# A change to a kernel

A Trainium2 kernel in raw Bass. Each change is traced through the code before it is run; then its result is given, and at the end why.

## The inputs

The reference program's inputs, by name, type and shape:

~~~text
x: float32 [3327, 256]
adj: float32 [3327, 3327]
L0_gnn_W: float32 [512, 256]
L0_gnn_a_w: float32 [256]
L0_gnn_a_b: float32 []
L0_gnn_fc_w: float32 [256, 256]
L0_gnn_fc_b: float32 [256]
L0_ffn_router_w: float32 [64, 256]
L0_ffn_w1: float32 [1024, 256]
L0_ffn_b1: float32 [1024]
L0_ffn_w2: float32 [256, 1024]
L0_ffn_b2: float32 [256]
L1_gnn_W_neigh: float32 [256, 256]
L1_gnn_b_neigh: float32 [256]
L1_gnn_W_self: float32 [256, 256]
L1_gnn_b_self: float32 [256]
L1_ffn_Wg: float32 [256, 8]
L1_ffn_bg: float32 [8]
L1_ffn_W1: float32 [8, 256, 1024]
L1_ffn_b1: float32 [8, 1024]
L1_ffn_W2: float32 [8, 512, 256]
L1_ffn_b2: float32 [8, 256]
~~~

## The kernel

This version passes the check below. Parts that the changes do not touch are left out, as marked.

~~~python
# ... lines 1 to 3 stand in the diff
ALU = mybir.AluOpType
ACT = mybir.ActivationFunctionType
AX_X = mybir.AxisListType.X
F32 = mybir.dt.float32
F16 = mybir.dt.float16
BF16 = mybir.dt.bfloat16
I32 = mybir.dt.int32
ds = bass.ds
P = 128
N = 3327
T = -(-N // P)
NP = T * P
D = 256
KD = D // P
EPS = 1e-5
ALPHA = 0.2
FAR = float(2 ** 53)
EDGE_SCALE = float(2 ** 126)
H_SCALE = float(2 ** 11)
P_SCALE = float(2 ** 15)
FULL = float(2 ** 15)
TINY = 1e-18
ROW_BOUND = float(D ** 0.5)
assert T % 2 == 0 and NP - N < P
ROW = D + 2
def wait(eng, sem, value):
    if not (isinstance(value, int) and value <= 0):
        eng.wait_ge(sem, value)
def steps(eng, body, first, last, total, unroll=2):
    assert (last - first) % unroll == 0 and unroll % 2 == 0
    for t in range(first):
        body(t, t % 2)
    with eng.Fori(first, last - unroll + 1, unroll) as i:
        for u in range(unroll):
            body(i + u, (first + u) % 2)
    for t in range(last, total):
        body(t, t % 2)
# ... lines 41 to 54 left out
def settled(eng, passed, *waits):
    for sem, count in waits:
        wait(eng, sem, count)
    eng.sem_inc(passed, 1)
class RowNorm:
    def __init__(self, nc, ctx, make, name, stats):
        sb = lambda n: ctx.enter_context(nc.sbuf_tensor(f"{name}_{n}", [P, T], F32))
# ... lines 62 to 64 left out
        self.chain, self.var_done, self.std_done = (make(f"{name}_{n}") for n in ("chain", "var_done", "std_done"))
    def deviation(self, act):
        act.wait_ge(self.var_done, 1)
        self.nc.scalar.activation(self.std[:, :], self.var[:, :], ACT.Sqrt).then_inc(self.std_done, 1)
    def finish(self, dve):
        v = self.nc.vector
        step = Chain(dve, self.chain)
        even, odd = (lambda n: self.stats[:, :, n]), (lambda n: self.stats[:, :, 3 + n])
        v.tensor_tensor(self.sum[:, :], even(1), odd(1), ALU.add).then_inc(self.chain, 1)
        v.tensor_tensor(self.gap[:, :], even(1), odd(1), ALU.subtract).then_inc(self.chain, 1)
        v.tensor_tensor(self.m2[:, :], even(2), odd(2), ALU.add).then_inc(self.chain, 1)
# ... lines 76 to 79 left out
        v.tensor_scalar(self.var_in[:, :], self.m2[:, :], 1.0 / D, EPS, ALU.mult, ALU.add).then_inc(self.chain, 1)
        step.count = 6
        dve.wait_ge(self.chain, 6)
        v.scalar_tensor_tensor(self.var[:, :], self.gap2[:, :], 0.25, self.var_in[:, :], ALU.mult,
                               ALU.add).then_inc(self.var_done, 1)
        dve.wait_ge(self.std_done, 1)
        step(v.reciprocal(self.rstd[:, :], self.std[:, :]))
    def normalise(self, h, rows, t):
        return self.nc.vector.tensor_scalar(h, rows, self.mean[:, ds(t, 1)], self.rstd[:, ds(t, 1)],
                                            ALU.subtract, ALU.mult)
class Chain:
    def __init__(self, eng, sem):
        self.eng, self.sem, self.count = eng, sem, 0
    def __call__(self, instruction):
        self.count += 1
        instruction.then_inc(self.sem, 1)
        self.eng.wait_ge(self.sem, self.count)
CK = [(c, min(c + 4, T)) for c in range(0, T, 4)]
XG = [(0, 4), (4, 10), (10, 18), (18, T)]
# ... lines 99 to 112 stand in the diff
        probs = [sb(f"probs{u}", [P, NP]) for u in range(2)]
# ... lines 114 to 184 stand in the diff
                        sp.wait_ge(mask_ready, t - 1)
                        sp.dma_start(adjf[u][:, :], adjv[t, :, :]).then_inc(adj_in[u], 16)
                    sp.dma_start(slots[t, :, :, :], blank[:, :].unsqueeze(1).to_broadcast([P, E1, ROW])
                                 ).then_inc(zeroed, 16)
            steps(sp, load, FIRST, LAST, T)
# ... lines 190 to 293 stand in the diff
        def _(dve):
            v = nc.vector
            v.memset(unit[:, :], 1.0).then_inc(unit_set, 1)
            v.memset(big[:, :], FAR).then_inc(pad_set, 1)
            v.memset(blank[:, :], 0.0).then_inc(pad_set, 1)
            for u in range(2):
                v.memset(probs[u][:, N:NP], 0.0).then_inc(pad_set, 1)
            def row_moments(n):
                a, b = XG[n]
                dve.wait_ge(x_in[n], 16)
                for i in range(a, b):
# ... lines 305 to 374 stand in the diff
            def iteration(t, u):
# ... lines 376 to 494 stand in the diff
                                                       (low, G[:, j, 0:D]))):
                        mm = nc.tensor.matmul(acc[u][:, 0:D], left, right, start=(j == 0 and n == 0),
                                              stop=(j == T - 1 and n == 2))
                if g == NG - 1:
                    mm.then_inc(acc_ready, 1)
            def iteration(t, u):
                if live(t):
                    turn(t, u, 0)
                    turn(t, u, 1)
                if live(t - 1):
# ... lines 505 to 540 stand in the diff
F0 = 1024
MF = F0 // P
CH = 2 * P
NCH = NP // CH
AHEAD = 6
E1 = 8
NADJ, NROW, COUNT_AT, TURN_ROWS_AT, ROUTE_AT = 4, 4, 8, 8, 18
F1 = 512
KF = F1 // P
NS = (2 * NP - E1) // P + E1
# ... lines 551 to 558 stand in the diff
        sem = semaphores(nc, ctx)
        X, ident, stats = t["X"], t["ident"], t["stats"]
        norm = RowNorm(nc, ctx, sem, "r0_ln", stats)
        h = sb("r0_h", [P, 2, 2, D])
        hT = [sb(f"r0_hT{u}", [P, KD, CH]) for u in range(4)]
        room = t["W1"][:, :, :, :, :].rearrange("p e k w n -> p (e k w n)")
# ... lines 565 to 575 left out
        G = sb("G", [P, MF, CH])
        Gp = [[sb(f"G_{n}{u}", [P, MF, CH], F16) for n in ("hi", "lo")] for u in range(2)]
        Y, H = t["own"], t["H"]
        spare = H[:, :, :].rearrange("p t n -> p (t n)").bitcast(F32)
        field = lambda n: spare[:, n * T * E0:(n + 1) * T * E0].rearrange("p (t e) -> p t e", t=T)
        unit = sb("unit", [P, P])
# ... lines 582 to 590 left out
        reach, rreach, g_scale = sb("reach", [P, 1]), sb("rreach", [P, 1]), sb("g_scale", [P, 1])
# ... lines 592 to 595 left out
        chosen, earlier = sb("chosen", [P, T, E0], F16), sb("earlier", [P, T, E0], F16)
# ... lines 597 to 600 left out
        ps = lambda n: ctx.enter_context(nc.psum_tensor("c_" + n, [P, 512], F32))
        psT, psH, psY = ([ps(f"{n}{u}") for u in range(2)] for n in ("psT", "psH", "psY"))
        psR = [ps(f"psR{u}") for u in range(2)]
        count_bank = [psR[1], psR[0], psT[0], psT[1]]
        r_in, w1_in, w2_in, c_in = sem("c_r"), sem("c_w1"), sem("c_w2"), sem("c_c")
        h_done, turned, hT_ready, hi_ready, lo_ready = sem("c_h"), sem("c_turned"), sem("c_hT"), sem("c_hi"), sem("c_lo")
        routed, L_taken = sem("c_routed"), sem("c_L")
        unit_set, squared, summed, rooted = sem("c_unit"), sem("c_sq"), sem("c_sum"), sem("c_root")
        scale_chain, w_hi, w_lo = sem("c_scale"), sem("c_whi"), sem("c_wlo")
        hidden, active, G_hi, G_lo = sem("c_hidden"), sem("c_active"), sem("c_Ghi"), sem("c_Glo")
        y_done, y_taken, x_ready, stats_done = sem("c_y"), sem("c_ytaken"), sem("c_x"), sem("c_stats")
# ... lines 612 to 660 left out
        def _(pool):
# ... lines 662 to 664 left out
            def residual(i):
                pool.wait_ge(y_taken, i // 2 + 1)
                nc.gpsimd.tensor_scalar(Y[:, i, :], Y[:, i, :], gate[:, i:i + 1], None, ALU.mult).then_inc(gated, 1)
                pool.wait_ge(gated, i + 1)
                nc.gpsimd.tensor_tensor(X[:, i, :], Y[:, i, :], X[:, i, :], ALU.add).then_inc(x_ready, 1)
# ... lines 670 to 678 left out
        def _(pe):
# ... lines 680 to 747 left out
            def turn_rows(r):
                pe.wait_ge(rows_done, 2 * r + 2)
                wait(pe, rowT_lo, r - 1)
                for k in range(KD):
                    for s in range(2):
                        mm = nc.tensor.transpose(psT[r % 2][:, (2 * k + s) * P:(2 * k + s + 1) * P],
                                                 h[:, r % 2, s, k * P:(k + 1) * P], ident[:, :])
                mm.then_inc(rows_turned, 1)
# ... lines 756 to 799 left out
        def _(act):
# ... lines 801 to 830 left out
            def neighbour_hi(i):
                act.wait_ge(proj_done, i + 1)
                nc.scalar.activation(H[:, i, 0:D], psR[i % 2][:, D:2 * D], ACT.Copy,
                                     scale=1.0 / (ROW_BOUND * H_SCALE)).then_inc(HN_hi, 1)
# ... lines 835 to 842 left out
            def gelu(c, b):
                act.wait_ge(hidden, 4 * c + b + 1)
                wait(act, G_lo, 4 * (c - 1) + b + 1)
                for m in (2 * b, 2 * b + 1):
                    op = nc.scalar.activation(G[:, m, :], psH[b % 2][:, (m % 2) * CH:(m % 2 + 1) * CH], ACT.Gelu,
                                              bias=b1[:, m:m + 1], scale=w1_back[:, :])
# ... lines 849 to 915 left out
            def normalise(q):
                wait(dve, turned, q - 1)
                for s in range(2):
                    norm.normalise(h[:, q % 2, s, :], X[:, 2 * q + s, :], 2 * q + s).then_inc(h_done, 1)
# ... lines 920 to 937 left out
            def row_moments(i):
                dve.wait_ge(x_ready, i + 1)
                v.bn_stats(stats[:, i, :], X[:, i, :]).then_inc(stats_done, 1)
                dve.wait_ge(stats_done, i + 1)
                v.bn_aggr(moments[:, i, :], stats[:, i, :]).then_inc(moments_ready, 1)
# ... lines 943 to 1131 left out
def aggregation_and_experts(nc, t, dram, out):
    with ExitStack() as ctx:
        sb = lambda n, s, d=F32: ctx.enter_context(nc.sbuf_tensor(n, s, d))
        sem = semaphores(nc, ctx)
        X, H, own, ident = t["X"], t["H"], t["own"], t["ident"]
# ... lines 1137 to 1144 left out
        row_stats = [sb(f"row_stats{u}", [P, 6]) for u in range(2)]
# ... lines 1146 to 1149 left out
        hT = sb("hT_r", [P, 2, KD, P])
        places, Wg, bg, descending, region = t["places"], t["Wg"], t["bg"], t["desc1"], t["region"]
        logits, score, rest, place = (sb(n, [P, 2, E1]) for n in ("logits", "score", "rest", "place"))
# ... lines 1153 to 1158 left out
        PS = ctx.enter_context(nc.psum_tensor("PS2", [P, 8, 512], F32))
        acc = [PS[:, u, :] for u in range(2)]
        psT, psC, psR = PS[:, 2, :], PS[:, 3, :], PS[:, 4, :]
        at = [0]
# ... lines 1163 to 1185 left out
        tile_f, expert_f, shift, source_f = (sb(n, [P, NS]) for n in ("tile_f", "expert_f", "shift", "source_f"))
# ... lines 1187 to 1192 left out
        adj_in = t["adj_in"]
        ones_set = sem("d_ones")
        acc_ready, deg_ready, rdeg_ready, out_ready, x_ready = (sem("d_acc"), sem("d_deg"), sem("d_rdeg"), sem("d_out"),
                                                                sem("d_x"))
        stats_done, moments_ready, std_ready, rstd_ready = (sem("d_stats"), sem("d_moments2"), sem("d_std2"),
                                                            sem("d_rstd2"))
        h_ready, h_turned, hT_ready, logits_done = sem("d_h2"), sem("d_h_turned"), sem("d_hT"), sem("d_logits")
# ... lines 1200 to 1205 left out
        x_in = [sem(f"f_x{u}") for u in range(2)]
        stored = [sem(f"f_stored{u}") for u in range(2)]
        lo_ready, taken, place_ready = sem("f_lo"), sem("f_kept"), sem("f_place")
        x_turned, hi_ready, hid_ready, hb_ready, silu_ready, act_ready = (sem("f_xt"), sem("f_xT"), sem("f_h"), sem("f_hb"),
                                                                          sem("f_silu"), sem("f_act"))
        a_turned, actT_ready, y_ready, yw_ready, ys_ready = (sem("f_at"), sem("f_aT"), sem("f_y"), sem("f_yw"), sem("f_ys"))
        weight_waits = sem("f_weight_waits")
        balanced, weighed, bw_ready, store_waits = sem("f_balanced"), sem("f_weighed"), sem("f_bw"), sem("f_store_waits")
        table_chain, total_ready, tables_ready = sem("f_chain"), sem("f_total"), sem("f_tables")
# ... lines 1215 to 1217 left out
        TOTAL = T + 4
# ... lines 1219 to 1228 left out
        def live(i):
            return 0 <= i < T
# ... lines 1231 to 1268 left out
            def deviation(i):
                act.wait_ge(moments_ready, i + 2)
                wait(act, rstd_ready, i // 2)
                nc.scalar.activation(std[:, :], moments[(i // 2) % 2][:, :, 1], ACT.Sqrt, bias=eps[:, :]).then_inc(std_ready, 1)
# ... lines 1273 to 1349 left out
        def _(pe):
# ... lines 1351 to 1363 left out
            def turn_rows(i):
                pe.wait_ge(h_ready, i + 2)
                wait(pe, hT_ready, i // 2)
                for u in range(2):
                    for k in range(KD):
                        mm = nc.tensor.transpose(psT[:, (u * KD + k) * P:(u * KD + k + 1) * P],
                                                 rows[:, row_slot(i), u, 0, k * P:(k + 1) * P], ident[:, :])
                mm.then_inc(h_turned, 1)
# ... lines 1372 to 1418 left out
            def iteration(s, u):
# ... lines 1420 to 1454 left out
        def _(dve):
# ... lines 1456 to 1459 left out
            def residual(i):
                u = i % 2
                dve.wait_ge(acc_ready, i + 1)
                v.tensor_scalar(degree[u][:, :], acc[u][:, D:D + 1], EPS, HN_scale[:, :], ALU.add,
                                ALU.mult).then_inc(deg_ready, 1)
                dve.wait_ge(deg_ready, i + 1)
                v.reciprocal(rdegree[u][:, :], degree[u][:, :]).then_inc(rdeg_ready, 1)
                dve.wait_ge(rdeg_ready, i + 1)
                v.scalar_tensor_tensor(own[:, i, :], acc[u][:, 0:D], rdegree[u][:, :], own[:, i, :], ALU.mult,
                                       ALU.add).then_inc(out_ready, 1)
                dve.wait_ge(out_ready, i + 1)
                v.scalar_tensor_tensor(X[:, i, :], own[:, i, :], 0.0, X[:, i, :], ALU.max, ALU.add).then_inc(x_ready, 1)
# ... lines 1472 to 1480 left out
            def normalise(i):
                m = moments[(i // 2) % 2]
                dve.wait_ge(std_ready, i // 2 + 1)
                v.reciprocal(rstd[:, :], std[:, :]).then_inc(rstd_ready, 1)
                dve.wait_ge(rstd_ready, i // 2 + 1)
                wait(dve, scattered[row_slot(i)], 64 * (i // 2 // NROW))
                for u in range(2):
                    v.tensor_scalar(rows[:, row_slot(i), u, 0, 0:D], X[:, i + u, :], m[:, u, 0:1], rstd[:, u:u + 1],
                                    ALU.subtract, ALU.mult).then_inc(h_ready, 1)
                v.tensor_copy(rows[:, row_slot(i), :, :, D], places[:, i:i + 2, :]).then_inc(token_ready, 1)
            def two_best(i):
                at = i * 5
# ... lines 1493 to 1572 left out
            def iteration(s, u):
# ... lines 1574 to 1621 left out
        def _(pool):
            def load(i):
                if live(i):
                    wait(pool, acc_ready, i - NADJ + 1 if i >= 2 * NADJ else 0)
                    pool.dma_start(adjh[i % NADJ][:, :], adjv[i, :, :]).then_inc(adj_in[i % NADJ], 16)
# ... lines 1627 to 1647 left out
            def store(s, u):
                settled(pool, store_waits, (bw_ready, s + 1), (yw_ready, s + 1))
                nc.gpsimd.tensor_tensor(ys[u][:, :], yw[u][:, :], bw[u][:, :], ALU.add).then_inc(ys_ready, 1)
                settled(pool, store_waits, (ys_ready, s + 1), (place_ready, s + 1))
                if not isinstance(s, int) or s > 0:
                    settled(pool, store_waits, (stored[1 - u], 8 * (s + u)))
                pool.indirect_dma_start(out=out, in_=ys[u][:, :], in_offset=None,
                                        out_offset=bass.IndirectOffsetOnAxis(ap=place_i[u][:, 0:1], axis=0),
                                        compute_op=ALU.add).then_inc(stored[u], 16)
# ... lines 1657 to 1660 left out
def gnn_program(nc, dram, out):
    with ExitStack() as ctx:
        sb = lambda n, s, d=F32: ctx.enter_context(nc.sbuf_tensor(n, s, d))
        t = {"X": sb("X", [P, T, D]), "ident": sb("ident", [P, P]), "stats": sb("stats", [P, T, 6])}
# ... lines 1665 to 1675 left out
        t["adj_in"] = [ctx.enter_context(nc.semaphore(f"adjT_in{u}")) for u in range(NADJ)]
# ... lines 1677 to 1684 left out
def kernel(**inputs):
    import numpy as np
    import concourse.bacc as bacc
    from concourse.bass_utils import run_bass_kernel_spmd
    a = {k: np.asarray(v) for k, v in inputs.items()}
    full = lambda v, shape: np.ascontiguousarray(np.broadcast_to(v, shape))
    flip = lambda v: np.ascontiguousarray(v.T)
    adj = np.pad(a["adj"], ((0, NP - N), (0, NP - N)))
# ... lines 1693 to 1698 stand in the diff
        "ab": full(a["L0_gnn_a_b"].reshape(1, 1), (P, 1)),
        "ident": np.eye(P, dtype=np.float32),
        "fcw": np.ascontiguousarray(a["L0_gnn_fc_w"]),
        "fcb": full(a["L0_gnn_fc_b"], (P, D)),
        "rwT": flip(a["L0_ffn_router_w"]),
        "order0": full(np.arange(E0, 0, -1, dtype=np.float32) / (2 * E0), (P, E0)),
        "tri": np.triu(np.ones((P, P), np.float16), 1),
        "ones": np.ones((P, P), np.float16),
# ... lines 1707 to 1732 left out
    dram = {k: nc.dram_tensor(k + "_dram", v.shape, mybir.dt.from_np(v.dtype), kind="ExternalInput").ap()
            for k, v in arrays.items()}
# ... lines 1735 to 1739 left out
~~~

## The check

Each version is built for the chip and then run in the instruction-level simulator with its race detector on. The run must end, and the outputs must be finite and agree with the reference within bounds. A version can fail by a data race, a semaphore race, a deadlock, NaN or inf, wrong values, a read of memory that it has not written, or a refusal by the build. The simulator fills memory that was never written with NaN and refuses most reads of bytes that still belong to an earlier tile.

## Change 1, to the kernel above

~~~diff
--- before.py
+++ after.py
@@ -1,3 +1,4 @@
+import math
 from contextlib import ExitStack
 import concourse.bass as bass
 from concourse import mybir
@@ -99,14 +100,17 @@
 TG = [(0, 8), (8, 16), (16, 24), (24, T)]
 NG = len(TG)
 NPAIR = T // 2
+LOG_P_SCALE = 15 * math.log(2.0)
+def wide(ap, shape):
+    return ap.unsqueeze(2).to_broadcast(shape)
 def attention(nc, t, dram):
     with ExitStack() as ctx:
         sb = lambda n, s, d=F32: ctx.enter_context(nc.sbuf_tensor(n, s, d))
         sem = semaphores(nc, ctx)
         X, ident, stats = t["X"], t["ident"], t["stats"]
         G = sb("G", [P, T, 2 * D], F16)
-        S1 = sb("S1", [P, T])
         S2row = sb("S2row", [P, NP])
+        S2low = sb("S2low", [P, NP])
         adjf = [sb(f"adjf{u}", [P, NP]) for u in range(2)]
         bias = [sb(f"maskbias{u}", [P, NP], BF16) for u in range(2)]
         score = [sb(f"score{u}", [P, NP]) for u in range(2)]
@@ -114,71 +118,66 @@
         PT = sb("PT", [P, 4, NP], F16)
         PThi = [PT[:, 2 * u, :] for u in range(2)]
         PTlo = [PT[:, 2 * u + 1, :] for u in range(2)]
-        hT_flat = PT[:, :, :].rearrange("p q n -> p (q n)").bitcast(F32)
-        fcwx = sb("fcwx", [P, KD, D + 2])
-        fcw = sb("fcw", [P, KD, D])
-        WT = sb("WT", [P, KD, 2 * D])
+        xT = PT[:, :, :].rearrange("p q n -> p (q n)").bitcast(F32).rearrange("p (t k n) -> p t k n", t=T, k=KD)
+        WT = score[1][:, 0:KD * 2 * D].rearrange("p (k n) -> p k n", k=KD)
+        fcw = score[1][:, KD * 2 * D:KD * 3 * D].rearrange("p (k n) -> p k n", k=KD)
+        raw = sb("raw", [P, 8 * P])
+        fcwx = raw[:, 0:KD * (D + 2)].rearrange("p (k n) -> p k n", k=KD)
+        unit = raw[:, 8 * P - P:8 * P]
         aw = sb("aw", [P, KD])
-        ab = sb("ab", [P, 1])
-        U2b = sb("U2b", [P, KD, P])
-        unit = sb("unit", [P, P])
+        ab, ab_low = sb("ab", [P, 1]), sb("ab_low", [P, 1])
         fsq, fnorm, ffloor, frecip, g_scale, g_back = (sb(n, [P, 1]) for n in ("fsq", "fnorm", "ffloor", "frecip",
                                                                                "g_scale", "g_back"))
-        hbuf = sb("hbuf", [P, 8, D])
-        big = sb("big", [P, 1])
+        row_gain = sb("row_gain", [P, T])
+        S12 = sb("S12", [P, T, 2])
+        S1low = sb("S1low", [P, T])
+        big, spent = sb("big", [P, 1]), sb("spent", [P, 1])
         small = lambda n: [sb(f"{n}{u}", [P, 1]) for u in range(2)]
-        rowmax, shifted, leaky, straight, sloped, total = (small(n) for n in ("rowmax", "shifted", "leaky", "straight",
-                                                                              "sloped", "total"))
-        rtotal = sb("rtotal", [P, T])
-        rscale = sb("rscale", [P, T])
+        rowmax, shift_by, total, rtotal, rscale = (small(n) for n in ("rowmax", "shift_by", "total", "rtotal", "rscale"))
+        attended = [sb(f"attended{u}", [P, D]) for u in range(2)]
         blank = sb("blank", [P, ROW])
         lsum, lmean, lgap, lgap2, lm2, lvar_in, lvar, lstd, lrstd = (sb(f"ln0_{n}", [P, T]) for n in (
             "sum", "mean", "gap", "gap2", "m2", "var_in", "var", "std", "rstd"))
         PS = ctx.enter_context(nc.psum_tensor("PS", [P, 8, 512], F32))
-        psT = [PS[:, 2 * g:2 * g + 2, :].rearrange("p b n -> p (b n)") for g in range(2)]
-        acc = [PS[:, 4 + u, :] for u in range(2)]
-        psG = [PS[:, 2 + 2 * q:4 + 2 * q, :] for q in range(2)]
+        psT = [PS[:, 2 * g:2 * g + 2, :].rearrange("p b n -> p (b n)") for g in range(3)]
+        acc = [PS[:, 6 + u, :] for u in range(2)]
+        psG = [PS[:, b:b + 2, :] for b in (2, 4, 0)]
         psR = [PS[:, 6 + q, :] for q in range(2)]
+        psU, psM = PS[:, 0, :], PS[:, 1, :]
         x_in = [sem(f"x_in{n}") for n in range(len(XG))]
-        ident_in, u_in, fcw_in = sem("a_ident"), sem("a_uin"), sem("a_fcw")
-        x_stats, var_done, std_done = sem("a_xstats"), sem("a_var"), sem("a_std")
-        h_done, h_turned, hT_ready = sem("a_h"), sem("a_turned"), sem("a_hT")
-        u_done, u_copied, row_done, row_copied = sem("a_u"), sem("a_ucp"), sem("a_row"), sem("a_rowcp")
+        xT_in = [sem(f"xT_in{n}") for n in range(len(XG))]
+        ident_in, u_in, fcw_in, ab_in = sem("a_ident"), sem("a_uin"), sem("a_fcw"), sem("a_ab")
+        x_stats, var_done, std_done, gained = sem("a_xstats"), sem("a_var"), sem("a_std"), sem("a_gain")
+        u_done, u_copied, mean_done, centred = sem("a_u"), sem("a_ucp"), sem("a_mean"), sem("a_centred")
+        row_done, row_copied = sem("a_row"), sem("a_rowcp")
         ln_chain = [sem(f"a_chain{n}") for n in range(len(XG))]
-        g_done, g_hi, g_lo, fcb_added = sem("a_g"), sem("a_ghi"), sem("a_glo"), sem("a_fcb")
-        unit_set, f_squared, f_summed, f_rooted, f_chain = (sem("a_unit"), sem("a_fsq"), sem("a_fsum"), sem("a_froot"),
-                                                            sem("a_fchain"))
+        g_done, g_hi, g_lo, s_ready, fcb_added = sem("a_g"), sem("a_ghi"), sem("a_glo"), sem("a_s"), sem("a_fcb")
+        s_low, unit_set, f_squared, f_summed, f_rooted, f_chain = (sem("a_slow"), sem("a_unit"), sem("a_fsq"),
+                                                                   sem("a_fsum"), sem("a_froot"), sem("a_fchain"))
         zeroed, spare_in, pad_set, mask_waits = sem("b_zeroed"), sem("b_spare"), sem("b_pad"), sem("b_mask_waits")
         adj_in = [sem(f"adj_in{u}") for u in range(2)]
-        mask_ready, masked_ready, small_ready, shift_ready = sem("b_mask"), sem("b_masked"), sem("b_small"), sem("b_shift")
-        straight_ready, sloped_ready = sem("b_straight"), sem("b_sloped")
+        mask_ready, leaky_ready, masked_ready, shift_ready = sem("b_mask"), sem("b_leaky"), sem("b_masked"), sem("b_shift")
         probs_ready, turned, hi_ready, lo_ready = sem("b_probs"), sem("b_turned"), sem("b_hi"), sem("b_lo")
-        acc_ready, scale_ready, x_ready, stats_done = sem("b_acc"), sem("b_scale"), sem("b_x"), sem("b_stats")
+        pool_hi, pool_lo, exp_waits, add_waits = sem("b_pool_hi"), sem("b_pool_lo"), sem("b_exp_waits"), sem("b_add_waits")
+        inverted, acc_ready, scale_ready, weighed = sem("b_inverted"), sem("b_acc"), sem("b_scale"), sem("b_weighed")
+        x_ready, stats_done = sem("b_x"), sem("b_stats")
         block = ctx.enter_context(nc.Block())
         adjv = dram["adj"].rearrange("(t p) j -> t p j", p=P)
         slots = dram["slot_rows"].rearrange("(t s p) d -> t p s d", p=P, s=E1)
-        FIRST, LAST, TOTAL = 4, T - 4, T + 2
+        FIRST, LAST, TOTAL = 4, T - 4, T + 3
         def live(t):
             return not isinstance(t, int) or 0 <= t < T
-        def hT(c, k):
-            a, b = CK[c]
-            at = a * KD * P + k * (b - a) * P
-            return hT_flat[:, at:at + (b - a) * P]
-        def hT_tile(i, k):
-            c = i // 4
-            return hT(c, k)[:, (i - CK[c][0]) * P:(i - CK[c][0] + 1) * P]
         @block.sync
         def _(sp):
             for n, (a, b) in enumerate(XG):
+                sp.dma_start(xT[:, a:b, :, :], dram["xT"][:, a:b, :, :]).then_inc(xT_in[n], 16)
                 sp.dma_start(X[:, a:b, :], dram["x"][:, a:b, :]).then_inc(x_in[n], 16)
-            for n in range(len(XG)):
-                sp.wait_ge(x_in[n], 16)
-            sp.wait_ge(fcw_in, 16)
             for u in range(2):
                 sp.dma_start(adjf[u][:, :], adjv[u, :, :]).then_inc(adj_in[u], 16)
             sp.wait_ge(pad_set, 4)
             sp.dma_start(blank[:, D:D + 1], dram["spare"]).then_inc(spare_in, 16)
             sp.wait_ge(spare_in, 16)
+            sp.wait_ge(adj_in[1], 16)
             def load(t, u):
                 if live(t):
                     if not isinstance(t, int) or t > 1:
@@ -190,104 +189,118 @@
             sp.wait_ge(zeroed, 16 * T)
         @block.gpsimd
         def _(pool):
+            pool.wait_ge(adj_in[1], 16)
             for a, b in XG:
-                pool.wait_ge(h_done, b)
+                pool.wait_ge(x_stats, b)
                 fcb = dram["fcb"].unsqueeze(1).to_broadcast([P, b - a, D])
                 pool.dma_start(X[:, a:b, :], fcb, accum_op=ALU.add).then_inc(fcb_added, 16)
-            pool.wait_ge(fcb_added, 16 * len(XG))
+            def shift(t, u):
+                settled(pool, add_waits, (masked_ready, t + 1))
+                nc.gpsimd.tensor_scalar(shift_by[u][:, :], rowmax[u][:, :], -1.0, LOG_P_SCALE,
+                                        ALU.mult, ALU.add).then_inc(shift_ready, 1)
+            def split(t, u, g):
+                a, b = TG[g]
+                settled(pool, add_waits, (hi_ready, NG * t + g + 1))
+                nc.gpsimd.tensor_copy(PThi[u][:, a * P:b * P], raw[:, :]).then_inc(pool_hi, 1)
+                settled(pool, add_waits, (pool_hi, t + 1))
+                nc.gpsimd.tensor_tensor(PTlo[u][:, a * P:b * P], raw[:, :], PThi[u][:, a * P:b * P],
+                                        ALU.subtract).then_inc(pool_lo, 1)
+            def residual(t, u):
+                if isinstance(t, int) and t == 0:
+                    pool.wait_ge(fcb_added, 16 * len(XG))
+                settled(pool, add_waits, (weighed, t + 1))
+                nc.gpsimd.tensor_tensor(X[:, t, :], X[:, t, :], attended[u][:, :], ALU.add).then_inc(x_ready, 1)
+            def iteration(t, u):
+                if live(t + 2):
+                    shift(t + 2, u)
+                if live(t):
+                    split(t, u, 2)
+                if live(t - 2):
+                    residual(t - 2, u)
+            shift(0, 0)
+            shift(1, 1)
+            steps(pool, iteration, FIRST, LAST, TOTAL)
         @block.scalar
         def _(act):
-            act.dma_start(ident[:, :], dram["ident"]).then_inc(ident_in, 16)
             act.dma_start(WT[:, :, :], dram["WT"].rearrange("(k p) n -> p k n", p=P)).then_inc(u_in, 16)
             act.dma_start(aw[:, :], dram["aw"]).then_inc(u_in, 16)
-            act.dma_start(ab[:, :], dram["ab"]).then_inc(u_in, 16)
             act.dma_start(fcw[:, :, :], dram["fcw"].rearrange("(k p) n -> p k n", p=P)).then_inc(fcw_in, 16)
+            act.dma_start(ident[:, :], dram["ident"]).then_inc(ident_in, 16)
+            act.dma_start(ab[:, :], dram["ab"]).then_inc(ab_in, 16)
             def deviation(n):
                 a, b = XG[n]
                 act.wait_ge(var_done, n + 1)
                 nc.scalar.activation(lstd[:, a:b], lvar[:, a:b], ACT.Sqrt).then_inc(std_done, 1)
-            def hT_back(c):
-                a, b = CK[c]
-                act.wait_ge(h_turned, c + 1)
-                nc.scalar.copy(hT_flat[:, a * KD * P:b * KD * P], psT[0][:, 0:(b - a) * KD * P]).then_inc(hT_ready, 1)
             def row_back(c):
                 a, b = CK[c]
                 act.wait_ge(row_done, c + 1)
-                nc.scalar.copy(S2row[:, a * P:b * P], psR[c % 2][:, 0:(b - a) * P]).then_inc(row_copied, 1)
-            def G_hi(q):
-                act.wait_ge(g_done, q + 1)
-                if q == 0:
-                    act.wait_ge(f_chain, 4)
-                nc.scalar.activation(G[:, 2 * q:2 * q + 2, 0:D], psG[q % 2][:, :, 0:D], ACT.Copy,
-                                     scale=g_scale[:, :]).then_inc(g_hi, 1)
+                nc.scalar.activation(S2row[:, a * P:b * P], psR[c % 2][:, 0:(b - a) * P], ACT.Identity,
+                                     bias=ab[:, :]).then_inc(row_copied, 1)
+                nc.scalar.activation(S2low[:, a * P:b * P], psR[c % 2][:, 0:(b - a) * P], ACT.Identity,
+                                     bias=ab_low[:, :], scale=ALPHA).then_inc(row_copied, 1)
+            def G_hi(i):
+                act.wait_ge(g_done, i // 2 + 1)
+                nc.scalar.activation(G[:, i, 0:D], psG[(i // 2) % 3][:, i % 2, 0:D], ACT.Copy,
+                                     scale=row_gain[:, i:i + 1]).then_inc(g_hi, 1)
             def hi(t, u, g):
                 a, b = TG[g]
                 act.wait_ge(turned, NG * t + g + 1)
                 if g == 0:
                     wait(act, acc_ready, t - 1)
-                nc.scalar.activation(PThi[u][:, a * P:b * P], psT[g % 2][:, 0:(b - a) * P], ACT.Copy,
-                                     scale=P_SCALE).then_inc(hi_ready, 1)
+                if g == 2:
+                    settled(act, exp_waits, (pool_lo, t))
+                    nc.scalar.copy(raw[:, :], psT[g % 3][:, 0:(b - a) * P]).then_inc(hi_ready, 1)
+                    return
+                nc.scalar.copy(PThi[u][:, a * P:b * P], psT[g % 3][:, 0:(b - a) * P]).then_inc(hi_ready, 1)
             def no_edge(t, u):
                 act.wait_ge(adj_in[u], 8 * (t - u) + 16)
                 wait(act, masked_ready, t - 1)
                 nc.scalar.activation(bias[u][:, 0:N], adjf[u][:, 0:N], ACT.Relu, bias=big[:, :],
                                      scale=-EDGE_SCALE).then_inc(mask_ready, 1)
-            def straight_exp(t, u):
-                act.wait_ge(shift_ready, 2 * t + 2)
-                wait(act, turned, NG * (t - 1))
-                nc.scalar.activation(probs[u][:, 0:N], score[u][:, 0:N], ACT.Exp,
-                                     bias=straight[u][:, :]).then_inc(straight_ready, 1)
-            def sloped_exp(t, u):
-                act.wait_ge(straight_ready, t + 1)
-                nc.scalar.activation(score[u][:, 0:N], score[u][:, 0:N], ACT.Exp, bias=sloped[u][:, :],
-                                     scale=ALPHA).then_inc(sloped_ready, 1)
+            def exponent(t, u):
+                settled(act, exp_waits, (shift_ready, t + 1), (turned, NG * (t - 1)), (inverted, t - 1))
+                nc.scalar.activation(probs[u][:, 0:N], score[u][:, 0:N], ACT.Exp, bias=shift_by[u][:, :],
+                                     accum_out=total[u][:, :]).then_inc(probs_ready, 1)
+            def weigh(t, u):
+                settled(act, exp_waits, (acc_ready, t + 1), (scale_ready, t + 1), (x_ready, t - 1))
+                nc.scalar.activation(attended[u][:, :], acc[u][:, 0:D], ACT.Copy,
+                                     scale=rscale[u][:, :]).then_inc(weighed, 1)
             def iteration(t, u):
-                if live(t + 1):
-                    straight_exp(t + 1, 1 - u)
                 if live(t):
                     hi(t, u, 0)
+                if live(t + 1):
+                    exponent(t + 1, 1 - u)
+                if live(t - 2):
+                    weigh(t - 2, u)
+                if live(t):
                     hi(t, u, 1)
-                if live(t + 1):
-                    sloped_exp(t + 1, 1 - u)
-                if live(t):
                     hi(t, u, 2)
                     hi(t, u, 3)
                 if live(t + 3):
                     no_edge(t + 3, 1 - u)
             deviation(0)
-            deviation(1)
-            hT_back(0)
-            deviation(2)
-            hT_back(1)
-            row_back(0)
-            deviation(3)
-            hT_back(2)
-            row_back(1)
             act.wait_ge(fcw_in, 16)
             nc.scalar.activation(probs[0][:, 0:KD * D], fcw[:, :, :].rearrange("p k d -> p (k d)"), ACT.Square,
                                  accum_out=fsq[:, :]).then_inc(f_squared, 1)
-            hT_back(3)
-            row_back(2)
             act.wait_ge(f_summed, 1)
-            nc.scalar.activation(fnorm[:, :], psG[0][:, 0, 0:1], ACT.Sqrt).then_inc(f_rooted, 1)
+            nc.scalar.activation(fnorm[:, :], psU[:, 2 * KD:2 * KD + 1], ACT.Sqrt).then_inc(f_rooted, 1)
+            act.wait_ge(ab_in, 16)
             act.wait_ge(pad_set, 4)
+            for n, (a, b) in enumerate(XG):
+                if n > 0:
+                    deviation(n)
+                if n == len(XG) - 1:
+                    nc.scalar.activation(spent[:, :], big[:, :], ACT.Exp, scale=-1.0).then_inc(exp_waits, 1)
+                act.wait_ge(gained, n + 1)
+                for i in range(a, b):
+                    G_hi(i)
+                    if i % 4 == 3 and i >= 7:
+                        row_back((i - 7) // 4)
+            for c in range((T - 8) // 4 + 1, len(CK)):
+                row_back(c)
             no_edge(0, 0)
-            hT_back(4)
-            row_back(3)
-            hT_back(5)
-            row_back(4)
-            hT_back(6)
-            row_back(5)
-            row_back(6)
-            G_hi(0)
-            G_hi(1)
             no_edge(1, 1)
-            straight_exp(0, 0)
-            G_hi(2)
-            G_hi(3)
-            sloped_exp(0, 0)
-            for q in range(4, NPAIR):
-                G_hi(q)
+            exponent(0, 0)
             no_edge(2, 0)
             steps(act, iteration, FIRST, LAST, TOTAL)
         @block.vector
@@ -305,70 +318,49 @@
                     v.bn_stats(stats[:, i, :], X[:, i, :]).then_inc(x_stats, 1)
                 even, odd = (lambda m: stats[:, a:b, m]), (lambda m: stats[:, a:b, 3 + m])
                 dve.wait_ge(x_stats, b)
-                v.tensor_tensor(lsum[:, a:b], even(1), odd(1), ALU.add).then_inc(ln_chain[n], 1)
                 v.tensor_tensor(lgap[:, a:b], even(1), odd(1), ALU.subtract).then_inc(ln_chain[n], 1)
                 v.tensor_tensor(lm2[:, a:b], even(2), odd(2), ALU.add).then_inc(ln_chain[n], 1)
-                dve.wait_ge(ln_chain[n], 3)
-                v.tensor_scalar(lmean[:, a:b], lsum[:, a:b], 0.5, None, ALU.mult).then_inc(ln_chain[n], 1)
+                dve.wait_ge(ln_chain[n], 2)
                 v.tensor_tensor(lgap2[:, a:b], lgap[:, a:b], lgap[:, a:b], ALU.mult).then_inc(ln_chain[n], 1)
                 v.tensor_scalar(lvar_in[:, a:b], lm2[:, a:b], 1.0 / D, EPS, ALU.mult, ALU.add).then_inc(ln_chain[n], 1)
-                dve.wait_ge(ln_chain[n], 6)
+                dve.wait_ge(ln_chain[n], 4)
                 v.scalar_tensor_tensor(lvar[:, a:b], lgap2[:, a:b], 0.25, lvar_in[:, a:b], ALU.mult,
                                        ALU.add).then_inc(var_done, 1)
-            def inverse(n):
+            def gains(n):
                 a, b = XG[n]
                 dve.wait_ge(std_done, n + 1)
                 v.reciprocal(lrstd[:, a:b], lstd[:, a:b]).then_inc(ln_chain[n], 1)
-                dve.wait_ge(ln_chain[n], 7)
-            def normalise(n):
-                for i in range(*XG[n]):
-                    wait(dve, h_turned, (i - 8) // 4 + 1 if i >= 8 else 0)
-                    v.tensor_scalar(hbuf[:, i % 8, :], X[:, i, :], lmean[:, i:i + 1], lrstd[:, i:i + 1],
-                                    ALU.subtract, ALU.mult).then_inc(h_done, 1)
-            def G_lo(q):
-                dve.wait_ge(g_hi, q + 1)
-                v.scalar_tensor_tensor(G[:, 2 * q:2 * q + 2, D:2 * D], psG[q % 2][:, :, 0:D], g_scale[:, :],
-                                       G[:, 2 * q:2 * q + 2, 0:D], ALU.mult, ALU.subtract).then_inc(g_lo, 1)
-                v.tensor_scalar(S1[:, 2 * q:2 * q + 2], psG[q % 2][:, :, D], ab[:, :], None, ALU.add).then_inc(g_lo, 1)
+                dve.wait_ge(ln_chain[n], 5)
+                v.tensor_scalar(row_gain[:, a:b], lrstd[:, a:b], g_scale[:, :], None, ALU.mult).then_inc(gained, 1)
+                dve.wait_ge(gained, n + 1)
+            def row_scores(q):
+                dve.wait_ge(g_done, q + 1)
+                v.tensor_tensor(S12[:, 2 * q:2 * q + 2, :], psG[q % 3][:, :, D:D + 2],
+                                wide(lrstd[:, 2 * q:2 * q + 2], [P, 2, 2]), ALU.mult).then_inc(s_ready, 1)
+            def G_lo(i):
+                dve.wait_ge(g_hi, i + 1)
+                v.scalar_tensor_tensor(G[:, i, D:2 * D], psG[(i // 2) % 3][:, i % 2, 0:D], row_gain[:, i:i + 1],
+                                       G[:, i, 0:D], ALU.mult, ALU.subtract).then_inc(g_lo, 1)
+            def leaky(t, u):
+                settled(dve, mask_waits, (probs_ready, t - 1))
+                v.scalar_tensor_tensor(score[u][:, 0:N], S2low[:, 0:N], S1low[:, ds(t, 1)], S2row[:, 0:N], ALU.add,
+                                       ALU.max).then_inc(leaky_ready, 1)
             def masked(t, u):
-                settled(dve, mask_waits, (mask_ready, t + 1), (probs_ready, t - 1))
-                v.tensor_tensor_reduce(score[u][:, 0:N], S2row[:, 0:N], bias[u][:, 0:N], 1.0, -2 * FAR,
+                settled(dve, mask_waits, (mask_ready, t + 1), (leaky_ready, t + 1), (shift_ready, t - 1))
+                v.tensor_tensor_reduce(score[u][:, 0:N], score[u][:, 0:N], bias[u][:, 0:N], 1.0, -2 * FAR,
                                        ALU.subtract, ALU.max, rowmax[u][:, :]).then_inc(masked_ready, 1)
-            def shift(t, u):
-                dve.wait_ge(masked_ready, t + 1)
-                v.tensor_tensor(shifted[u][:, :], rowmax[u][:, :], S1[:, ds(t, 1)],
-                                ALU.add).then_inc(small_ready, 1)
-            def leak(t, u):
-                dve.wait_ge(small_ready, 2 * t + 1)
-                v.scalar_tensor_tensor(leaky[u][:, :], shifted[u][:, :], ALPHA, shifted[u][:, :],
-                                       ALU.mult, ALU.max).then_inc(small_ready, 1)
-            def exp_biases(t, u):
-                dve.wait_ge(small_ready, 2 * t + 2)
-                v.tensor_tensor(straight[u][:, :], S1[:, ds(t, 1)], leaky[u][:, :],
-                                ALU.subtract).then_inc(shift_ready, 1)
-                v.scalar_tensor_tensor(sloped[u][:, :], S1[:, ds(t, 1)], ALPHA, leaky[u][:, :], ALU.mult,
-                                       ALU.subtract).then_inc(shift_ready, 1)
-            def combine(t, u):
-                dve.wait_ge(sloped_ready, t + 1)
-                v.scalar_tensor_tensor(probs[u][:, 0:N], score[u][:, 0:N], 1.0, probs[u][:, 0:N], ALU.mult,
-                                       ALU.max, accum_out=total[u][:, :]).then_inc(probs_ready, 1)
             def lo(t, u, g):
                 a, b = TG[g]
                 dve.wait_ge(hi_ready, NG * t + g + 1)
-                v.scalar_tensor_tensor(PTlo[u][:, a * P:b * P], psT[g % 2][:, 0:(b - a) * P], P_SCALE,
-                                       PThi[u][:, a * P:b * P], ALU.mult, ALU.subtract).then_inc(lo_ready, 1)
+                v.tensor_tensor(PTlo[u][:, a * P:b * P], psT[g % 3][:, 0:(b - a) * P], PThi[u][:, a * P:b * P],
+                                ALU.subtract).then_inc(lo_ready, 1)
             def invert_total(t, u):
                 dve.wait_ge(probs_ready, t + 1)
-                v.reciprocal(rtotal[:, ds(t, 1)], total[u][:, :]).then_inc(scale_ready, 1)
+                v.reciprocal(rtotal[u][:, :], total[u][:, :]).then_inc(inverted, 1)
             def row_scale(t, u):
-                dve.wait_ge(scale_ready, 2 * t + 1)
-                v.tensor_scalar(rscale[:, ds(t, 1)], rtotal[:, ds(t, 1)], g_back[:, :], None,
-                                ALU.mult).then_inc(scale_ready, 1)
-            def residual(t, u):
-                dve.wait_ge(scale_ready, 2 * t + 2)
-                dve.wait_ge(acc_ready, t + 1)
-                v.scalar_tensor_tensor(X[:, t, :], acc[u][:, 0:D], rscale[:, ds(t, 1)], X[:, t, :], ALU.mult,
-                                       ALU.add).then_inc(x_ready, 1)
+                dve.wait_ge(inverted, t + 1)
+                wait(dve, weighed, t - 1)
+                v.tensor_scalar(rscale[u][:, :], rtotal[u][:, :], g_back[:, :], None, ALU.mult).then_inc(scale_ready, 1)
             def row_stats(t):
                 dve.wait_ge(x_ready, t + 1)
                 v.bn_stats(stats[:, t, :], X[:, t, :]).then_inc(stats_done, 1)
@@ -376,119 +368,96 @@
                 if live(t + 2):
                     masked(t + 2, u)
                 if live(t):
+                    lo(t, u, 0)
+                    invert_total(t, u)
+                    lo(t, u, 1)
                     row_scale(t, u)
-                if live(t - 2):
-                    residual(t - 2, u)
+                if live(t - 3):
+                    row_stats(t - 3)
                 if live(t):
-                    lo(t, u, 0)
-                if live(t - 2):
-                    row_stats(t - 2)
-                if live(t + 2):
-                    shift(t + 2, u)
-                if live(t):
-                    lo(t, u, 1)
-                if live(t + 2):
-                    leak(t + 2, u)
-                if live(t + 2):
-                    exp_biases(t + 2, u)
-                if live(t + 1):
-                    combine(t + 1, 1 - u)
-                if live(t):
-                    lo(t, u, 2)
                     lo(t, u, 3)
-                if live(t + 1):
-                    invert_total(t + 1, 1 - u)
+                if live(t + 3):
+                    leaky(t + 3, 1 - u)
             row_moments(0)
-            row_moments(1)
-            inverse(0)
-            normalise(0)
-            row_moments(2)
-            inverse(1)
-            normalise(1)
-            dve.wait_ge(u_done, 1)
             dve.wait_ge(fcw_in, 16)
             for k in range(KD):
-                v.tensor_copy(U2b[:, k, :], psR[1][:, 2 + k:3 + k].to_broadcast([P, P])).then_inc(u_copied, 1)
                 v.tensor_copy(fcwx[:, k, 0:D], fcw[:, k, :]).then_inc(u_copied, 1)
-                v.tensor_copy(fcwx[:, k, D:D + 2], psR[1][:, k:k + 3:2]).then_inc(u_copied, 1)
-            row_moments(3)
-            inverse(2)
-            normalise(2)
-            inverse(3)
-            normalise(3)
+            dve.wait_ge(u_done, 1)
+            for k in range(KD):
+                v.tensor_copy(fcwx[:, k, D:D + 2], psU[:, k:k + 3:2]).then_inc(u_copied, 1)
             dve.wait_ge(f_rooted, 1)
             v.tensor_scalar(ffloor[:, :], fnorm[:, :], TINY, None, ALU.max).then_inc(f_chain, 1)
             dve.wait_ge(f_chain, 1)
             v.reciprocal(frecip[:, :], ffloor[:, :]).then_inc(f_chain, 1)
-            v.tensor_scalar(g_back[:, :], ffloor[:, :], ROW_BOUND / (FULL * P_SCALE), None, ALU.mult).then_inc(f_chain, 1)
+            v.tensor_scalar(g_back[:, :], ffloor[:, :], ROW_BOUND / FULL, None, ALU.mult).then_inc(f_chain, 1)
             dve.wait_ge(f_chain, 3)
             v.tensor_scalar(g_scale[:, :], frecip[:, :], FULL / ROW_BOUND, None, ALU.mult).then_inc(f_chain, 1)
+            dve.wait_ge(mean_done, 1)
+            for k in range(KD):
+                v.scalar_tensor_tensor(fcwx[:, k, :], psM[:, 0:D + 2], -1.0 / D, fcwx[:, k, :], ALU.mult,
+                                       ALU.add).then_inc(centred, 1)
+            dve.wait_ge(ab_in, 16)
+            v.tensor_scalar(ab_low[:, :], ab[:, :], ALPHA, None, ALU.mult).then_inc(pad_set, 1)
             dve.wait_ge(f_chain, 4)
-            dve.wait_ge(u_in, 48)
-            G_lo(0)
-            G_lo(1)
-            dve.wait_ge(row_copied, len(CK))
-            dve.wait_ge(g_lo, 2)
-            def first_scores(t, u):
-                masked(t, u)
-                shift(t, u)
-                leak(t, u)
-                exp_biases(t, u)
-            first_scores(0, 0)
-            G_lo(2)
-            G_lo(3)
-            first_scores(1, 1)
-            G_lo(4)
-            G_lo(5)
-            G_lo(6)
-            combine(0, 0)
-            invert_total(0, 0)
-            for q in range(7, NPAIR):
-                G_lo(q)
-            dve.wait_ge(g_lo, 2 * NPAIR)
-            dve.wait_ge(fcb_added, 16 * len(XG))
+            for n, (a, b) in enumerate(XG):
+                if n > 0:
+                    row_moments(n)
+                gains(n)
+                for q in range(a // 2, b // 2):
+                    row_scores(q)
+                    G_lo(2 * q)
+                    G_lo(2 * q + 1)
+            dve.wait_ge(s_ready, NPAIR)
+            v.tensor_scalar(S1low[:, :], S12[:, :, 0], ALPHA - 1.0, None, ALU.mult).then_inc(s_low, 1)
+            dve.wait_ge(s_low, 1)
+            dve.wait_ge(row_copied, 2 * len(CK))
+            leaky(0, 0)
+            masked(0, 0)
+            leaky(1, 1)
+            masked(1, 1)
+            leaky(2, 0)
             steps(dve, iteration, FIRST, LAST, TOTAL)
         @block.tensor
         def _(pe):
-            def turn_rows(c):
-                a, b = CK[c]
-                wait(pe, hT_ready, c)
-                for i in range(a, b):
-                    pe.wait_ge(h_done, i + 1)
+            def project(q):
+                wait(pe, g_lo, 2 * (q - 2))
+                for i in (2 * q, 2 * q + 1):
+                    for n, (a, b) in enumerate(XG):
+                        if i == a:
+                            pe.wait_ge(xT_in[n], 16)
                     for k in range(KD):
-                        at = (k * (b - a) + i - a) * P
-                        mm = nc.tensor.transpose(psT[0][:, at:at + P], hbuf[:, i % 8, k * P:(k + 1) * P], ident[:, :])
-                mm.then_inc(h_turned, 1)
-            def score_row(c):
-                a, b = CK[c]
-                pe.wait_ge(hT_ready, c + 1)
-                wait(pe, row_copied, c - 1)
-                for k in range(KD):
-                    mm = nc.tensor.matmul(psR[c % 2][:, 0:(b - a) * P], U2b[:, k, :], hT(c, k), start=(k == 0),
-                                          stop=(k == KD - 1))
-                mm.then_inc(row_done, 1)
-            def project(q):
-                wait(pe, g_lo, 2 * (q - 1))
-                for j in range(2):
-                    for k in range(KD):
-                        mm = nc.tensor.matmul(psG[q % 2][:, j, 0:D + 2], hT_tile(2 * q + j, k), fcwx[:, k, :],
+                        mm = nc.tensor.matmul(psG[q % 3][:, i % 2, 0:D + 2], xT[:, i, k, :], fcwx[:, k, :],
                                               start=(k == 0), stop=(k == KD - 1))
                 mm.then_inc(g_done, 1)
+            def spread(q):
+                c = q // 2
+                pe.wait_ge(s_ready, q + 1)
+                wait(pe, row_copied, 2 * (c - 1))
+                for i in (2 * q, 2 * q + 1):
+                    at = (i - CK[c][0]) * P
+                    mm = nc.tensor.transpose(psR[c % 2][:, at:at + P], S12[:, i, 1:2].to_broadcast([P, P]), ident[:, :])
+                if 2 * q + 2 == CK[c][1]:
+                    mm.then_inc(row_done, 1)
             def turn(t, u, g):
                 a, b = TG[g]
                 if g == 0:
                     pe.wait_ge(probs_ready, t + 1)
-                wait(pe, hi_ready, NG * t + g - 1)
-                wait(pe, lo_ready, NG * t + g - 1)
+                if g == 2:
+                    wait(pe, hi_ready, NG * (t - 1) + 3)
+                else:
+                    wait(pe, lo_ready, 3 * t + (g == 3))
                 for j in range(a, b):
-                    mm = nc.tensor.transpose(psT[g % 2][:, (j - a) * P:(j - a + 1) * P],
+                    mm = nc.tensor.transpose(psT[g % 3][:, (j - a) * P:(j - a + 1) * P],
                                              probs[u][:, j * P:(j + 1) * P], ident[:, :])
                 mm.then_inc(turned, 1)
             def products(t, u, g):
                 a, b = TG[g]
-                pe.wait_ge(lo_ready, NG * t + g + 1)
+                if g == 2:
+                    pe.wait_ge(pool_lo, t + 1)
+                else:
+                    pe.wait_ge(lo_ready, 3 * t + (1, 2, 0, 3)[g])
                 if g == 0:
-                    wait(pe, x_ready, t - 1)
+                    wait(pe, weighed, t - 1)
                 for j in range(a, b):
                     high, low = PThi[u][:, j * P:(j + 1) * P], PTlo[u][:, j * P:(j + 1) * P]
                     for n, (left, right) in enumerate(((high, G[:, j, 0:D]), (high, G[:, j, D:2 * D]),
@@ -505,36 +474,35 @@
                     products(t - 1, 1 - u, 0)
                 if live(t):
                     turn(t, u, 2)
+                if live(t - 1):
+                    products(t - 1, 1 - u, 1)
+                if live(t):
                     turn(t, u, 3)
                 if live(t - 1):
-                    products(t - 1, 1 - u, 1)
                     products(t - 1, 1 - u, 2)
                     products(t - 1, 1 - u, 3)
-            pe.wait_ge(u_in, 48)
+            pe.wait_ge(u_in, 32)
             for m in range(2 * KD):
                 for k in range(KD):
-                    mm = nc.tensor.matmul(psR[1][:, m:m + 1], WT[:, k, m * P:(m + 1) * P], aw[:, k:k + 1],
+                    mm = nc.tensor.matmul(psU[:, m:m + 1], WT[:, k, m * P:(m + 1) * P], aw[:, k:k + 1],
                                           start=(k == 0), stop=(k == KD - 1))
             mm.then_inc(u_done, 1)
-            pe.wait_ge(ident_in, 16)
-            turn_rows(0)
-            turn_rows(1)
-            pe.wait_ge(u_copied, 3 * KD)
-            score_row(0)
-            turn_rows(2)
-            score_row(1)
             pe.wait_ge(unit_set, 1)
             pe.wait_ge(f_squared, 1)
-            nc.tensor.matmul(psG[0][:, 0, 0:1], unit[:, :], fsq[:, :], start=True, stop=True).then_inc(f_summed, 1)
-            for c in range(3, len(CK)):
-                turn_rows(c)
-                score_row(c - 1)
-            score_row(len(CK) - 1)
-            pe.wait_ge(f_rooted, 1)
-            for q in range(NPAIR):
-                project(q)
-            pe.wait_ge(g_lo, 2 * NPAIR)
-            pe.wait_ge(pad_set, 4)
+            nc.tensor.matmul(psU[:, 2 * KD:2 * KD + 1], unit[:, :], fsq[:, :], start=True, stop=True).then_inc(f_summed, 1)
+            pe.wait_ge(u_copied, 2 * KD)
+            for k in range(KD):
+                mm = nc.tensor.matmul(psM[:, 0:D + 2], unit[:, :], fcwx[:, k, :], start=(k == 0), stop=(k == KD - 1))
+            mm.then_inc(mean_done, 1)
+            pe.wait_ge(ident_in, 16)
+            pe.wait_ge(centred, KD)
+            for q in range(NPAIR + 2):
+                if q < NPAIR:
+                    project(q)
+                if q >= 2:
+                    spread(q - 2)
+            pe.wait_ge(row_copied, 2 * len(CK))
+            pe.wait_ge(g_lo, T)
             steps(pe, iteration, FIRST, LAST, TOTAL)
 E0 = 64
 CAP = 256
@@ -551,8 +519,6 @@
 SLOT_TILES = E1 * T
 assert NS * P >= 2 * NP
 assert NCH * CH == NP and AHEAD < NCH
-def wide(ap, shape):
-    return ap.unsqueeze(2).to_broadcast(shape)
 def capacity_ffn(nc, t, dram):
     with ExitStack() as ctx:
         sb = lambda n, s, d=F32: ctx.enter_context(nc.sbuf_tensor("c_" + n, s, d))
@@ -1693,6 +1659,7 @@
     adj_tiles = np.ascontiguousarray(adj.reshape(T, P, T, P).transpose(0, 3, 2, 1)).reshape(T, P, NP)
     arrays = {
         "x": np.ascontiguousarray(np.pad(a["x"], ((0, NP - N), (0, 0))).reshape(T, P, D).transpose(1, 0, 2)),
+        "xT": np.ascontiguousarray(np.pad(a["x"], ((0, NP - N), (0, 0))).reshape(T, P, KD, P).transpose(3, 0, 2, 1)),
         "adj": adj,
         "WT": flip(a["L0_gnn_W"]),
         "aw": flip(a["L0_gnn_a_w"].reshape(KD, P)),
~~~

### Trace

1. Hunks in order.
 - Import `math`; add `LOG_P_SCALE`; move `wide` to an earlier place.
 - Buffers: `S2low`, `raw`, `S12`, `S1low`, `row_gain` and `attended` are new. `xT` lies over `PT`, `WT`/`fcw` over `score[1]`, `fcwx`/`unit` over `raw`.
 - PSUM: `psT` has three 2-bank groups (0-1, 2-3, 4-5), `acc` and `psR` have 6-7, `psG` has 2-3, 4-5, 0-1, `psU` is 0, `psM` is 1.
 - SP loads `xT` and drops its waits before `adjf`. Pool gains `shift`, `split`, `residual`.
 - ACT: one `exponent`, `weigh`, two-copy `row_back`, per-tile `G_hi`.
 - DVE: `gains`, `row_scores`, `leaky`, in-place `masked`.
 - PE: projection from raw x, `spread`, new waits in `turn`/`products`. `TOTAL` = 29. Host adds `"xT"`.

2. Space. Large buffers: X, G, adjf, score, probs and PT are 26624 each, 159744 bytes; S2row, S2low and bias are 39936. With raw 4096, attended 2048, blank 1032, LayerNorm 936, stats 624, ident 512 and S12, S1low, row_gain 416, the sum is 209344. The [P, 1] tensors add under 900 even at 32 bytes each. The Trainium skill gives about 208 KiB usable, 212992. Other entries made in `gnn_program` are left out. The change itself adds 19904 and removes 18280, a growth of 1624. The visible sum fits.

3. Overlays. `xT` needs 26*2*128 = 6656 floats, and `PT` holds 4*3328/2 = 6656. `score[1]` uses 1536 of 3328. `raw` uses 0:516 and 896:1024. Is a view overwritten while live? `leaky(1, 1)` first overwrites `score[1]`; DVE has passed `u_done` and `f_rooted`, after the readings of WT and fcw. PT and raw are first overwritten after `turned`, and PE reaches `turn` only after `g_lo, T`, past every projection. Closed.

4. Algebra. Host transpose gives `xT[p,t,k,n] = x[tP+n, kP+p]`, the stationary layout needed. `unit` sums fcwx over all 256 rows, and -1/D centres it, so the product equals (x-mean)W; `row_gain` supplies rstd. For scores, max(S2low-0.8*S1, S2row) is leaky(s)-S1, and softmax ignores the row constant. `LOG_P_SCALE` is in both numerator and total, so `g_back` rightly loses P_SCALE. A row without edges has score about -2^53 and shift 2^53, hence exp(0), finite. Peak 2^15 fits fp16.

5. Setup on banks 0 and 1. `project(2)` writes `psG[2]` with `wait(pe, g_lo, 0)`, which is skipped. Can it overwrite `psU` or `psM` early? PE waits `centred, KD`; DVE's centring follows `f_rooted` and itself reads `psM`. All three readers are covered.

6. Same bank, different columns. PE writes `psU[:, 4:5]` after `f_squared`, while DVE may read `psU[:, k:k+3:2]` after `u_done`; nothing orders these two. Also `row_scores` waits only `g_done`, so DVE reads columns D:D+2 of a bank whose columns 0:D `G_hi` reads on ACT. The bytes are disjoint, so no value is changed: `start=True` on column 4 clears bits, not data. On silicon the Trainium skill calls both pairs bank collisions, whichever columns are touched. Whether the check's detector counts by bank for disjoint columns, the Trainium skill does not say. This stays an open risk of type B.

7. Projection ring. `project(q)` waits `g_lo 2(q-2)`, meaning G_lo up to tile 2(q-3)+1, the previous user of `psG[q%3]`: q=3 waits 2, q=12 waits 20. `spread` signals row_done at q=1,3,5,7,9,11,12, seven times. It waits `row_copied 2(c-1)`, both copies of chunk c-2. ACT calls row_back at i=7,11,15,19,23, then c=5,6. `row_back(0)` needs spread(1), after project(3), which needs G_lo(1); no cycle. `row_back(3)` at i=19 needs spread(7) after project(9), g_lo 14; also earlier. `deviation(n)` waits `row_moments(n)`, behind only the preceding group's G_lo. Closed.

8. `ab_low` raises pad_set to 5 while ACT waits 4. Could row_back read it early? `row_back` waits row_done, hence s_ready, from a later DVE instruction; the DVE queue is strict FIFO, and DVE instructions finish in sequence through its drain. Closed. `spread`'s zero-step broadcast input is an SBUF source stepping within the partition, and `wide` gives [P,2,2]. Pool operands are all SBUF; each DVE tensor op has at most one PSUM input.

9. First scores. ACT runs no_edge(0), no_edge(1), exponent(0), no_edge(2). Pool's four fcb DMAs wait x_stats 4, 10, 18, 26, all met before scores. masked(0) gives masked_ready 1, shift(0) gives shift_ready 1, exponent(0) gives probs_ready 1, which `leaky(2, 0)` needs. The accumulating DMAs touch X only after bn_stats read it, and residual(0) waits 64.

10. Loop t=0. PE turns 0, 1, 2, then g=3 waits lo_ready 1, from `lo(0,0)`, behind masked(2): mask_ready 3, leaky_ready 3, shift_ready 1, all available. ACT exponent(1) needs shift_ready 2, done before the loop. `leaky(3)` needs probs_ready 2. Pool split(0) needs hi_ready 3. All move.

11. Middle t=10. `turn(10,.,0)` waits lo_ready 30, so tile 9's g=3 has left `psT[0]`; g=3 waits 31, so tile 10's g=0 has left it. g=2 waits hi_ready 39, the raw copy of tile 9. ACT's raw write waits pool_lo 10. products(9) wait lo_ready 28, 29, pool_lo 10, lo_ready 30. PThi reuse waits acc_ready 9, products(8), whose buffer it is; Pool and DVE inherit this through hi_ready.

12. Small buffers at tile t. `rowmax`: masked waits shift_ready t-1. `shift_by`: leaky waits probs_ready t-1, so exponent(t-2) has read it before masked and shift. `total`: inverted t-1. `probs`: turned 4(t-1). `rscale`: weighed t-1. `attended`: x_ready t-1. `acc`: weighed t-1. Each names the use two tiles back. Order of weigh(t-2) before products(t-1,0) is acyclic, since products(t-2) ended in PE's previous iteration.

13. End. LAST = 22, so the loop covers 4..21 and t+3 reaches 24; the tail 22..28 runs as ints. residual(25) is at 27, row_stats(25) at 28. SP's final wait matches 16*T. Nothing is left waiting.

14. Weighing. Counts, overlays and arithmetic close. The riskiest new access is `project(2)` over `psU`/`psM`, closed by `pe.wait_ge(centred, KD)`. The bank sharing of step 6 is the only standing suspicion; it has no overlapping bytes. The forecast is a pass, with a bank conflict as the chief alternative.

Verdict before the run: it passes the check (chance of passing: 66 in 100).

### Result

The version failed with a data race.

~~~text
PsumBankConflict: PSUM bank conflict (core 0): DVE READ(PS) and the earlier PE WRITE(PS) both use PSUM bank 0, partitions 0-31, and nothing orders them: the earlier instruction is PE instruction #9 and engine DVE is only synchronized with PE instructions through #8.
Prior Instruction I-1144 :  PE Matmult wait:S[a_fsq]>=1 out=[dt.float32@PS_set+4:[[4096, 128], [1, 1]]] in=[dt.float32@fsq_set:[[1, 128], [1, 1]], dt.float32@raw_set+896:[[1024, 128], [1, 128]]] start_tensor_calc=True stop_tensor_calc=True tile_size=(128, 128) tile_position=(0, 0)  update:S[a_fsum]++1
Current Instruction I-692 : DVE TensorCopy wait:S[a_u]>=1 out=[dt.float32@raw_set+256:[[1024, 128], [1, 2]]] in=[dt.float32@PS_set:[[4096, 128], [2, 2]]]  update:S[a_ucp]++1
~~~

## Trying a fix

Step 6 found it: Prior I-1144, PE #9, writes `psU[:, 4:5]` in bank 0; Current I-692 is DVE's `fcwx` copy, synchronized through #8 only. PE must await `u_copied` first. Step 6's second pair, `row_scores` beside `G_hi`, needs `g_hi` for both tiles.

~~~diff
--- before.py
+++ after.py
@@ -335,5 +335,5 @@
                 dve.wait_ge(gained, n + 1)
             def row_scores(q):
-                dve.wait_ge(g_done, q + 1)
+                dve.wait_ge(g_hi, 2 * q + 2)
                 v.tensor_tensor(S12[:, 2 * q:2 * q + 2, :], psG[q % 3][:, :, D:D + 2],
                                 wide(lrstd[:, 2 * q:2 * q + 2], [P, 2, 2]), ALU.mult).then_inc(s_ready, 1)
@@ -490,6 +490,6 @@
             pe.wait_ge(unit_set, 1)
             pe.wait_ge(f_squared, 1)
+            pe.wait_ge(u_copied, 2 * KD)
             nc.tensor.matmul(psU[:, 2 * KD:2 * KD + 1], unit[:, :], fsq[:, :], start=True, stop=True).then_inc(f_summed, 1)
-            pe.wait_ge(u_copied, 2 * KD)
             for k in range(KD):
                 mm = nc.tensor.matmul(psM[:, 0:D + 2], unit[:, :], fcwx[:, k, :], start=(k == 0), stop=(k == KD - 1))
~~~

DVE's four `u_copied` increments need no `f_summed`, so the moved wait cannot cycle. `row_scores(q)` now follows `G_hi(2*q+1)`, which itself follows `g_done`. `row_back(c)` stands after `G_hi(4*c+7)` and needs only `row_scores(2*c+1)`, hence `G_hi(4*c+3)`, so ACT is never behind its own demand. No buffer or count changes. The loop's bank users are already ordered by the waits; a fault hidden in the loop remains the chief risk. Chance of passing: 80 in 100.

The patched version passed the check.

The pass confirms that the two hunks together end the reported conflict; neither was tested alone, and the patched version was not run on a chip. It cures the fault. The moved wait also keeps the `fnorm` read behind DVE's copies. `row_scores(q)` no longer overlaps the `G_hi` of its own two tiles.

The forecast's "stands after `G_hi(4*c+7)`" holds only for c up to 4: `row_back(5)` and `row_back(6)` follow `G_hi(25)`. "needs only `row_scores(2*c+1)`" fails for c = 6, where the last score is `row_scores(12)`. For c up to 4, PE's `spread(2*c+1)` also stands behind `project(2*c+3)`, but the `g_lo` wait there asks for `G_lo(4*c+1)`, which stands before `row_scores(2*c+1)` on DVE. `row_back(5)` and `row_back(6)` stand after every `G_hi`, so the conclusion that ACT is never behind its own demand still holds.

## Why change 1 failed

The rule that decides is on the Trainium skill's PSUM page: engines are kept apart by bank × quadrant, not by address. The check applied it to this pair.

Before the change these lines were protected: PE waited `u_copied` before the norm-sum matmul. The weight vectors lay in `psR[1]`, bank 7, and the norm sum in `psG[0]`, bank 2. `G_lo` waited `g_hi` before either of its reads of `psG`.

A chip would be harmed if the two overlapped: the page measures error 1004 and mostly wrong data for the reader.

The trace in hindsight. Step 6 found the exact pair and said "nothing orders these two". It then took disjoint bytes to mean that "no value is changed". The PSUM page it cites says that colliding readers mostly get wrong data. The check lists a data race, and the result shows that an unordered PE write and DVE read on one PSUM bank fail it, so step 14 should not have set this pair aside and forecast a pass.

Step 6's second pair, `row_scores` against `G_hi`, was also unordered in the failing version: both could start after `g_done`. The patched version does not have it, since `row_scores` now does `dve.wait_ge(g_hi, 2 * q + 2)`. The message does not name that pair and the failing run stopped earlier, so no run shows whether the check would have refused two reads.

Step 8 closed the `ab_low` read partly on DVE's drain. The Trainium skill's VectorE page says that the drain is not a data-visibility fence, but the closing does not rest on the drain alone: `row_back` waits row_done, hence s_ready, from a later DVE instruction, and the DVE queue is strict FIFO; no run faulted this access.

Step 12's last sentence is off by one tile. `products(t-1, 0)` waits `weighed` at t-2, which is `weigh(t-3)`, the previous reader of that `acc` bank. The wait does not ask for `weigh(t-2)`, which reads the other bank. This had no part in the failure.

To carry over. When a change lets different engines use one PSUM bank, check every pair of accesses by different engines for a semaphore path, by bank and quadrant; disjoint columns do not excuse a missing one.
